# Two attention layers, channel mixing and a routed expert feed-forward layer

A Trainium2 kernel in raw Bass, and a series of changes to it. Each change is traced through the code, then its result is given.

Each engine runs its own hand-written queue, and semaphores alone order the queues. The first attention and the channel mixing run over 18 slots. The second attention runs over 16 units of four heads, with most of the remaining small products placed beside it by `BESIDE1`, and a 16-step expert pipeline follows. PSUM banks have names (S0 to S3, T0, T1, A and M). `jobs_in_order` lists the named jobs that use them and `placed` numbers each job within its place, so that `claim`, `arrived`, `filled`, `emptied` and `copied` are waits on and increments of one full and one free counter per place. In the second attention VectorE takes row maxima of query-major scores `LEAD` heads ahead, PE turns the negated maxima into rows that ScalarE copies into `qst`, and ScalarE exponentiates the key-major scores that PE builds from the mask bias, the keys and those rows.

## The inputs

The reference program's inputs, by name, type and shape:

~~~text
x: float32 [4, 256, 128]
ctx_1024: float32 [4, 512, 128]
mask_BxSxS2_bf1: bool [4, 256, 512]
mask_Bx1xSxS2_ik1: int32 [4, 1, 256, 512]
L0_xattn_Wq: float32 [128, 128]
L0_xattn_Wkv: float32 [128, 256]
L0_xattn_Wo: float32 [128, 128]
L0_ffn_W_r: float32 [128, 128]
L0_ffn_W_k: float32 [128, 128]
L0_ffn_W_v: float32 [128, 128]
L0_ffn_mu_r: float32 [128]
L0_ffn_mu_k: float32 [128]
L1_xattn_wQ_w: float32 [128, 128]
L1_xattn_wQ_b: float32 [128]
L1_xattn_wK_w: float32 [128, 128]
L1_xattn_wK_b: float32 [128]
L1_xattn_wV_w: float32 [128, 128]
L1_xattn_wV_b: float32 [128]
L1_xattn_wO_w: float32 [128, 128]
L1_xattn_wO_b: float32 [128]
L1_ffn_router_w: float32 [8, 128]
L1_ffn_gate_w: float32 [8, 352, 128]
L1_ffn_up_w: float32 [8, 352, 128]
L1_ffn_down_w: float32 [8, 128, 352]
~~~

## The kernel

This version passes the check below. Parts that the changes do not touch are left out, as marked.

~~~python
import concourse.bass as bass
from concourse import mybir
from contextlib import ExitStack
F32 = mybir.dt.float32
BF16 = mybir.dt.bfloat16
I32 = mybir.dt.int32
U32 = mybir.dt.uint32
ALU = mybir.AluOpType
ACT = mybir.ActivationFunctionType
AX_X = mybir.AxisListType.X
P = 128
B, SQ, SK, D = 4, 256, 512, 128
QT, KT = SQ // P, SK // P
TILES = B * QT
TOK = B * SQ
H0, D0 = 2, 64
H1, D1 = 16, 8
SPLIT = 3
ROWS = SPLIT * SPLIT * D1
GH = 4
GROUPS = H1 // GH
UNITS = B * GROUPS
MROWS = 2 * GH
R = MROWS + ROWS
E, I = 8, 352
ITILES = [(0, 128), (128, 128), (256, 96)]
HALF = P // 2
PHASE_BATCHES = (range(B // 2), range(B // 2, B))
PHASE_TOK = tuple(SQ * len(bs) for bs in PHASE_BATCHES)
PHASE_STEPS = tuple((E + (n - E) // HALF + 1) // 2 for n in PHASE_TOK)
PHASE_AT = (0, PHASE_STEPS[0])
STEPS = sum(PHASE_STEPS)
BIN_HALVES = tuple(n // HALF for n in PHASE_TOK)
BINS_ROWS = tuple(HALF * (E * n + 2 * k - n) for n, k in zip(BIN_HALVES, PHASE_STEPS))
EXPERT = 2 * I + 3 * D
STAGES = 7
STAGES_SOONER = 3
BIG = float(2 ** 32)
EPS = 1e-5
VW = D1 + 1
ROW = 2 * D + 1
NO_TOKEN = 1 << 20
YBUFS = 8
W_SIZES = [("Wq0", 128), ("Wk0", 128), ("Wv0", 128), ("Wo0", 256), ("Wr", 128), ("Wk", 128), ("Wv", 128),
           ("wQ", 128), ("wK", 128), ("wV", 128), ("wO", 128), ("router", E), ("mu_r", 1), ("mu_k", 1),
           ("bQ", 1), ("bK", 1), ("bV", 128), ("bO", 128)]
W_FIRST = 3 * 128
C_SIZES = [("ident", 128), ("tri", 128), ("rank8", 64), ("floor8", 64), ("thresholds", E * BIN_HALVES[0]), ("upto", 64), ("bins", QT * E),
           ("ids", TILES), ("row0", PHASE_STEPS[0]), ("slot_tile", 2 * PHASE_STEPS[0] * E)]
C_FIRST = 128
# ... lines 51 to 56 left out
WCOL, WTOT = columns(W_SIZES)
CCOL, CTOT = columns(C_SIZES)
N0 = B * H0 * QT
SLOTS = N0 + 2
PLACE = {name: "A" for name in ("lnT", "q", "PV", "l2T", "rr", "vv", "l3T", "wO", "nT", "lg")}
PLACE |= {name: "M" for name in ("k0_", "wo", "kk", "fm", "oT", "pos", "Q")}
PLACE |= {name: "T" for name in ("v0_", "K", "V")}
MOVED = {}
AHEAD = 2
EARLY_AT = {"Q": 13, "parts": 13, "n0": -7, "q": -5, "k0_": -5, "PV": 5, "kk": 9, "wo": 6, "s2": 6, "n2": 7, "fm": 8, "n3": 12, "l2T": 8}
LATE_AT = {"k2": 9, "V": 4, "l3T": 12, "s0": -8, "rr": 9, "lnT": -6, "v0_": 2, "vv": 11, "s3": 11, "K": 3}
def beside0(offsets, extra):
    out = {u: list(extra.get(u, ())) for u in range(SLOTS)}
    for name, at in offsets.items():
        for b in range(AHEAD if at < 0 else 0, B):
            if 0 <= 4 * b + at < SLOTS:
                out[4 * b + at].append((name, b))
    return out
EARLY0 = beside0(EARLY_AT, {2: [("mix", 0)]})
LATE0 = beside0(LATE_AT, {5: [("c1k", 0)], 7: [("c1", 0)], 9: [("c1k", 1)], 10: [("c1", 1)], 13: [("c1k", 2), ("c1", 2)],
                          14: [("c1k", 3), ("c1", 3)]})
FIRST_Q = {15: (0, 4), 16: (4, 8), 17: (8, 12)}
LEAD = 6
BINS_FILLED_AT = {(2, 0): 0, (8, 0): 1}
BESIDE1 = {
    (0, 0): [("wo", 3)], (0, 1): [("s2", 3)], (0, 2): [("vv", 2)],
    (1, 0): [("s3", 2), ("n2", 3)], (1, 1): [("n3", 2)], (1, 2): [("l3T", 2)], (1, 3): [("l2T", 3)],
    (2, 1): [("Q", 2)], (2, 2): [("rr", 3)],
    (3, 0): [("parts", 2)], (3, 1): [("kk", 3)],
# ... lines 86 to 93 left out
}
BESIDE2 = {(0, 0): [("oT", 3)], (0, 2): [("wO", 3), ("s4", 3)], (1, 0): [("n4", 3)], (1, 2): [("nT", 3)], (2, 0): [("lg", 3), ("hot", 3)],
           (2, 2): [("pos", 3)], (3, 0): [("tabA", 1)], (3, 2): [("tabB", 1)]}
ROWS_SOONER = PHASE_STEPS[0]
ROWS_IN_AT = {4: (8, 9), 5: (10,), 6: (11, 12), 7: (13,), 8: (14,), 9: (15,)}
def experts_parts():
    return [(s, part) for s in range(-2, STEPS + 1) for part in range(3)]
def phase_of(b):
    return b // len(PHASE_BATCHES[0])
def scores_at(u):
    return (u + 4, u + 5) if u % 2 == 0 and u + 4 < N0 else ()
def jobs_in_order():
    jobs = [("lnT0", "A"), ("k0_0", "M"), ("q0", "A")] + [(f"S{v}", f"S{v}") for v in range(4)]
    jobs += [("lnT1", "A"), ("k0_1", "M"), ("q1", "A")]
    for u in range(SLOTS):
        jobs += [(f"S{v}", f"S{v % 4}") for v in scores_at(u)]
        jobs += [(f"{n}{b}", PLACE[n]) for n, b in EARLY0[u] if n in PLACE]
        if u < N0:
            jobs.append((f"T{u}", f"T{u % 2}"))
        jobs += [(f"{n}{b}", PLACE[n].replace("T", f"T{(u + 1) % 2}")) for n, b in LATE0[u] if n in PLACE]
        jobs += [(f"QS{n}", f"S{n % 4}") for n in range(*FIRST_Q.get(u, (0, 0)))]
    jobs.append(("X0", "M"))
    for u in range(UNITS):
        for j in range(GH):
            if j == 0 and u >= 1:
                jobs.append((f"W{u - 1}", "A"))
            if j == 2 and u + 1 < UNITS:
                jobs.append((f"X{u + 1}", "M"))
            if j == 3 and u >= 1:
                jobs.append((f"O{u - 1}", "M"))
            jobs += [(f"{n}{b}", MOVED.get((n, b), PLACE[n])) for n, b in BESIDE1.get((u, j), []) if n in PLACE]
    jobs += [(f"W{UNITS - 1}", "A"), (f"O{UNITS - 1}", "M")]
    for at in experts_parts():
        jobs += [(f"{n}{b}", "M") for n, b in BESIDE2.get(at, []) if n in PLACE]
    return jobs
def placed(jobs):
    used, out = {}, {}
    for name, at in jobs:
        out[name] = (at, used.get(at, 0))
        used[at] = used.get(at, 0) + 1
    return out, used
JOBS, JOBS_AT = placed(jobs_in_order())
# ... lines 136 to 143 left out
NORM = {name: k + 1 for k, name in enumerate(norms_in_order())}
SCALED_BY_POOL = {("n3", 2), ("n2", 3), ("n3", 3), ("n4", 0), ("n4", 1), ("n4", 2)}
NORM_OF = {"n0": "s0", "n2": "s2", "n3": "s3", "n4": "s4"}
def build(nc, x_d, ctxT_d, m0_d, m1_d, m1k_d, w_d, moe_d, c_d, sel_d, out_d):
    scrK = nc.dram_tensor("k_parts_dram", (B, SPLIT, P, SK), BF16, kind="Internal").ap()
    scrQ = nc.dram_tensor("q_parts_dram", (B, SPLIT, P, SQ), BF16, kind="Internal").ap()
    bins_d = [nc.dram_tensor(f"binned{ph}_dram", (n, ROW), F32, kind="Internal").ap() for ph, n in enumerate(BINS_ROWS)]
    with ExitStack() as ctx:
        def sb(name, shape, dt=F32):
            return ctx.enter_context(nc.sbuf_tensor(name, shape, dt))[:]
        def sem(name):
            return ctx.enter_context(nc.semaphore(name))
        ps = ctx.enter_context(nc.psum_tensor("banks", [P, 8, 512], F32))[:]
        PLACES = {f"S{k}": ps[:, k, :] for k in range(4)} | {f"T{k}": ps[:, 4 + k, :] for k in range(2)}
        PLACES |= {"A": ps[:, 6, :], "M": ps[:, 7, :]}
        k_raw = sb("k_region", [P, 16384])
        q_raw = sb("q_region", [P, 8192])
        p_raw = sb("p_region", [P, 8192])
        c_raw = sb("ctx_region", [P, 2048])
        m0b = sb("mask0_bias", [P, TILES * SK], BF16)
        m1b = sb("mask1_bias", [P, TILES, SK], BF16)
        m1kb = sb("mask1_bias_by_key", [P, B * KT, SQ], BF16)
        v1 = sb("values1", [P, B * KT, H1, VW])
        junk = sb("scores_unused", [P, 2, SK], BF16)
# ... lines 168 to 188 left out
        omu = sb("one_minus_mu", [P, 2])
        mn0 = sb("min0", [P, N0])
        den0 = sb("sum0", [P, N0])
        rd0 = sb("inv_sum0", [P, N0])
        mx1 = sb("max1", [P, 2, QT, GH])
        nm1 = sb("neg_max1_parts", [P, 2, QT, 2, GH], BF16)
        rden = sb("inv_sum1", [P, 2, QT, GH])
        def W(name):
            return w[:, WCOL[name][0]:WCOL[name][1]]
        def C(name):
            return cst[:, CCOL[name][0]:CCOL[name][1]]
        def x(t):
            return row[:, t, D:2 * D]
        def ln(t):
            return row[:, t, 0:D]
# ... lines 204 to 243 left out
        ln0_done, ln2_done, ln3_done, ln4_done = sem("ln0_done"), sem("ln2_done"), sem("ln3_done"), sem("ln4_done")
        dve_step = sem("dve_step")
        half_set, var_ready, rstd_ready = sem("half_set"), sem("var_ready"), sem("rstd_ready")
        m0_conv, m1_conv, m1k_conv = sem("m0_conv"), sem("m1_conv"), sem("m1k_conv")
        exp0 = sem("exp0")
        k_part, k_split, k_wr = sem("k_part"), sem("k_split"), sem("k_wr")
        q_split, q_wr = sem("q_split"), sem("q_wr")
        k_in = [sem(f"k_in{b}") for b in range(B)]
        q_in = [sem(f"q_in{b}") for b in range(B)]
        kact_done = sem("kact_done")
        xb_done = sem("xb_done")
        vones = sem("values_ones")
        nm_hi, rd_done = sem("neg_max1_high"), sem("inv_sum1_done")
        sq_ready, sq_used = sem("score_q_ready"), sem("score_q_used")
        negmax1 = sem("negmax1")
        st_ready, exp1 = sem("score_k_ready"), sem("exp1")
        moe_w_in, blank_set, ids_set = sem("moe_w_in"), sem("blank_set"), sem("ids_set")
        bins_blank = [sem(f"bins_blank{ph}") for ph in range(2)]
        staged = [sem(f"staged{r}") for r in range(STAGES)]
        onehot_done, slot_done, experts_done = sem("onehot_done"), sem("slot_done"), sem("experts_done")
        rows_done = sem("rows_done")
# ... lines 265 to 271 left out
        def bank(job):
            return PLACES[JOBS[job][0]]
        def half(job):
            return bank(job)[:, 0:SQ]
        def claim(eng, job):
            k, before = JOBS[job]
            if before:
                eng.wait_ge(free[k], before)
        def arrived(eng, job):
            k, before = JOBS[job]
            eng.wait_ge(full[k], before + 1)
        def filled(ins, job):
            ins.then_inc(full[JOBS[job][0]], 1)
        def emptied(ins, job):
            ins.then_inc(free[JOBS[job][0]], 1)
        def copied(eng, job):
            k, before = JOBS[job]
            eng.wait_ge(free[k], before + 1)
        def pipeline(step, first=-2, end=STEPS + 1):
            for s in range(first, end):
                step(s, s % 2, lambda n: 0 <= n < STEPS)
        @block.sync
        def _(sp):
            def rows_of(b):
                return x_d.rearrange("(t p) c -> p t c", p=P)[:, QT * b:QT * (b + 1), :]
            def context(b):
                sp.dma_start(c_raw[:, b * SK:(b + 1) * SK], ctxT_d[:, b * SK:(b + 1) * SK]).then_inc(ctx_in[b], 16)
            sp.dma_start(row[:, 0:QT, D:2 * D], rows_of(0)).then_inc(x_in[0], 16)
            sp.dma_start(ident, c_d[:, 0:C_FIRST]).then_inc(ident_in, 16)
# ... lines 301 to 311 left out
            def keys_out(b):
                sp.wait_ge(k_split, b + 1)
                sp.dma_start(scrK[b].rearrange("i p n -> p i n"), k_parts[:, b % 2, :, :]).then_inc(k_wr, 16)
            def keys_back(b):
                sp.wait_ge(k_wr, 16 * (b + 1))
                sp.dma_start(k_raw[0:MROWS, b * 4096:(b + 1) * 4096].rearrange("p (u n) -> p u n", u=GROUPS),
                             sel_d[0:MROWS, :].unsqueeze(1).broadcast_to([MROWS, GROUPS, GH * SK // 2])).then_inc(k_in[b], 16)
                sp.dma_start(kst[MROWS:R, b * H1 * SK:(b + 1) * H1 * SK],
                             scrK[b].rearrange("i (d h) n -> (i d) (h n)", h=H1).unsqueeze(1)
                             .broadcast_to([SPLIT * D1, SPLIT, H1 * SK])).then_inc(k_in[b], 16)
            def queries_out(b):
                sp.dma_start(q_raw[0:MROWS, b * 2048:(b + 1) * 2048].rearrange("p (u n) -> p u n", u=2),
                             sel_d[MROWS:2 * MROWS, :].unsqueeze(1).broadcast_to([MROWS, 2, 1024])).then_inc(q_in[b], 16)
                sp.wait_ge(q_split, b + 1)
                sp.dma_start(scrQ[b].rearrange("j p n -> p j n"), q_parts).then_inc(q_wr, 16)
# ... lines 327 to 343 left out
            queries_out(1)
            sp.wait_ge(m1k_conv, B)
            keys_back(3)
            queries_out(2)
            queries_out(3)
            sp.wait_ge(st_ready, 2 * GROUPS * GH)
            sp.dma_start(moe_w[:, 0:7 * EXPERT], moe_d[:, 0:7 * EXPERT]).then_inc(moe_w_in, 16)
            sp.wait_ge(st_ready, 3 * GROUPS * GH)
            sp.dma_start(moe_w[:, 7 * EXPERT:], moe_d[:, 7 * EXPERT:]).then_inc(moe_w_in, 16)
            second = {}
# ... lines 354 to 360 left out
            def weights_in(s):
                if s >= STAGES:
                    sp.wait_ge(y_ready, s - STAGES + 1)
                sp.dma_start(stage[:, s % STAGES, :], moe_d[:, bass.ds(second[s] * EXPERT, EXPERT)]).then_inc(staged[s % STAGES], 16)
# ... lines 365 to 368 left out
            whose(0, range(STAGES_SOONER, PHASE_STEPS[0]))
            sp.wait_ge(st_ready, UNITS * GH)
            for s in range(STAGES_SOONER, PHASE_STEPS[0]):
                weights_in(s)
# ... lines 373 to 381 left out
        def _(pool):
            g = nc.gpsimd
            def inverse_root(what, b):
                pool.wait_ge(var_ready, NORM[what, b])
                ts = slice(QT * b, QT * (b + 1))
                g.tensor_tensor(rstd[:, ts], veps[:, ts], mhalf[:, ts], ALU.pow).then_inc(rstd_ready, 1)
                kind = {"s2": "n2", "s3": "n3", "s4": "n4"}.get(what)
                if (kind, b) in SCALED_BY_POOL:
                    pool.wait_ge(rstd_ready, NORM[what, b])
                    for t in range(QT * b, QT * (b + 1)):
                        last = g.tensor_scalar(ln(t), x(t), mv[:, t, 0:1], rstd[:, t:t + 1], ALU.subtract, ALU.mult)
                    last.then_inc({"n2": ln2_done, "n3": ln3_done, "n4": ln4_done}[kind], 1)
            def mask0(t):
                c = slice(t * SK, (t + 1) * SK)
                pool.wait_ge(m0_in[t // QT], 16)
                g.tensor_scalar(m0b[:, c], m0u[:, c], 1.0, -3.4e38, ALU.subtract, ALU.mult).then_inc(m0_conv, 1)
            def split_keys(b):
                f, p = k_rest, k_parts[:, b % 2]
                copied(pool, f"K{b}")
                if b >= 2:
                    pool.wait_ge(k_wr, 16 * (b - 1))
                g.tensor_copy(p[:, 0, :], f).then_inc(k_part, 1)
                pool.wait_ge(k_part, 3 * b + 1)
                g.tensor_tensor(f, f, p[:, 0, :], ALU.subtract).then_inc(k_part, 1)
                pool.wait_ge(k_part, 3 * b + 2)
                g.tensor_copy(p[:, 1, :], f).then_inc(k_part, 1)
                pool.wait_ge(k_part, 3 * b + 3)
                g.tensor_tensor(p[:, 2, :], f, p[:, 1, :], ALU.subtract).then_inc(k_split, 1)
            def output_bias(b):
                pool.wait_ge(w_in, 16)
                pool.wait_ge(ln3_done, b + 1)
                xs = row[:, QT * b:QT * (b + 1), D:2 * D]
                g.tensor_tensor(xs, xs, W("bO").unsqueeze(1).broadcast_to([P, QT, D]), ALU.add).then_inc(xb_done, 1)
            g.memset(mhalf, -0.5).then_inc(half_set, 1)
            g.memset(ln2T[:, 0:1], 0.0).then_inc(row0_set, 1)
            g.memset(onesB, 1.0).then_inc(ones_set, 1)
            pool.wait_ge(half_set, 1)
            inverse_root("s0", 0)
            g.memset(v1[:, :, :, D1], 1.0).then_inc(vones, 1)
            pool.wait_ge(ident_in, 16)
            g.tensor_copy(identB, ident).then_inc(const_bf, 1)
            inverse_root("s0", 1)
            mask0(2)
            mask0(3)
            inverse_root("s0", 2)
            mask0(4)
            pool.wait_ge(c_in, 16)
            g.tensor_copy(triB, C("tri")).then_inc(tri_set, 1)
            g.tensor_copy(binsB, C("bins")).then_inc(tri_set, 1)
# ... lines 431 to 441 left out
            output_bias(0)
            inverse_root("s2", 2)
            inverse_root("s3", 1)
            split_keys(3)
            output_bias(1)
            copied(pool, f"V{B - 1}")
            g.memset(blank[:, 0:2 * D], 0.0).then_inc(blank_set, 1)
            g.memset(blank[:, 2 * D:ROW].bitcast(I32), NO_TOKEN).then_inc(blank_set, 1)
            inverse_root("s2", 3)
            inverse_root("s3", 2)
            output_bias(2)
            inverse_root("s3", 3)
            output_bias(3)
            def scatter(b):
                pool.wait_ge(ln4_done, b + 1)
                pool.wait_ge(slot_done, b + 1)
                pool.wait_ge(bins_blank[phase_of(b)], 16)
                for t in range(QT * b, QT * (b + 1)):
                    g.indirect_dma_start(bins_d[phase_of(b)], bass.IndirectOffsetOnAxis(ap=slot_u[:, t:t + 1], axis=0),
                                         row[:, t, :], None).then_inc(scattered, 16)
            def rows_in(s):
                ph = 0 if s < PHASE_AT[1] else 1
                pool.wait_ge(rows_done, 2 * (ph + 1))
                pool.wait_ge(scattered, 16 * QT * (PHASE_BATCHES[ph][-1] + 1))
                g.indirect_dma_start(gin[:, s, :], None, bins_d[ph], bass.IndirectOffsetOnAxis(ap=row_at[:, s:s + 1], axis=0))\
                    .then_inc(gin_in[s], 16)
            pool.wait_ge(ids_set, 1)
            for b in PHASE_BATCHES[0]:
                inverse_root("s4", b)
                scatter(b)
            inverse_root("s4", 2)
            for s in range(ROWS_SOONER // 2):
                rows_in(s)
            scatter(2)
            for s in range(ROWS_SOONER // 2, ROWS_SOONER):
                rows_in(s)
            def step(s, par, there):
                for n in ROWS_IN_AT.get(s, ()):
                    rows_in(n)
                for kind, b in BESIDE2.get((s, 0), []) + BESIDE2.get((s, 1), []) + BESIDE2.get((s, 2), []):
                    if kind == "s4":
                        inverse_root(kind, b)
                    if kind == "pos":
                        scatter(b)
                if there(s - 1):
                    pool.wait_ge(gin_in[s - 1], 16)
                    pool.wait_ge(y_copied, s)
                    g.indirect_dma_start(out_d, bass.IndirectOffsetOnAxis(ap=gin[:, s - 1, 2 * D:ROW].bitcast(U32), axis=0),
                                         yo[:, (s - 1) % YBUFS, :], None, bounds_check=TOK - 1, oob_is_err=False)\
                        .then_inc(out_done[(s - 1) % YBUFS], 16)
            pipeline(step)
        @block.scalar
        def _(act):
            a = nc.scalar
            def masks_in(b):
                act.dma_start(m0u[:, b * QT * SK:(b + 1) * QT * SK], m0_d[:, b * QT * SK:(b + 1) * QT * SK]).then_inc(m0_in[b], 16)
            def tokens(b):
                return slice(b * SQ, (b + 1) * SQ)
            def beside(kind, b):
                job = f"{kind}{b}"
                if kind == "lnT":
                    arrived(act, job)
                    emptied(a.activation(lnT[:, tokens(b)], half(job), ACT.Copy), job)
                if kind == "q":
                    arrived(act, job)
                    emptied(a.activation(q0T[:, tokens(b)], half(job), ACT.Copy, scale=-float(D0) ** -0.5), job)
                if kind == "k0_":
                    arrived(act, job)
                    emptied(a.activation(k0T[:, b * SK:(b + 1) * SK], bank(job), ACT.Copy), job)
                if kind == "v0_":
                    arrived(act, job)
                    emptied(a.activation(v0[:, b * KT:(b + 1) * KT, :], bank(job).rearrange("p (t c) -> p t c", t=KT), ACT.Copy), job)
                if kind == "K":
                    arrived(act, job)
                    if b >= 1:
                        act.wait_ge(k_split, b)
                    emptied(a.activation(k_rest, bank(job), ACT.Identity, bias=W("bK")), job)
                if kind == "l2T":
                    arrived(act, job)
                    act.wait_ge(row0_set, 1)
                    emptied(a.activation(ln2T[:, 1:SQ + 1], half(job), ACT.Copy), job)
                if kind == "PV":
                    arrived(act, job)
                    emptied(a.activation(lnT[:, tokens(b)], half(job), ACT.Copy), job)
                if kind == "kk":
                    arrived(act, job)
                    if b >= 1:
                        arrived(act, f"vv{b - 1}")
                    emptied(a.activation(kact, half(job), ACT.Relu), job)
                if kind == "rr":
                    arrived(act, job)
                    emptied(a.activation(gate, half(job).rearrange("p (t c) -> p t c", t=QT), ACT.Tanh, scale=0.5), job)
                if kind == "l3T":
                    arrived(act, job)
                    emptied(a.activation(ln3T, half(job), ACT.Copy), job)
                if kind == "oT":
                    arrived(act, job)
                    emptied(a.activation(lnT[:, tokens(b)], half(job), ACT.Copy), job)
                if kind == "nT":
                    arrived(act, job)
                    emptied(a.activation(n3T[:, tokens(b)], half(job), ACT.Copy), job)
# ... lines 543 to 564 left out
                    weights0_by_key(u - 1)
                for kind, b in EARLY0[u] + LATE0[u]:
                    beside(kind, b)
            def minus_max_rows(u):
                arrived(act, f"X{u}")
                src = half(f"X{u}")[:, 0:P].bitcast(BF16)[0:MROWS, :]
                dst = qst[0:MROWS, u * GH * SQ:(u + 1) * GH * SQ].rearrange("p (j q) -> p j q", j=GH)
                emptied(a.activation(dst, src.unsqueeze(1).broadcast_to([MROWS, GH, SQ]), ACT.Copy), f"X{u}")
            def copy_out(u):
                arrived(act, f"W{u}")
                if u >= 2:
                    arrived(act, f"O{u - 2}")
                emptied(a.activation(osb[:, u % 2, :], half(f"W{u}"), ACT.Copy), f"W{u}")
            def exps(u, j):
                n = 4 * u + j
                act.wait_ge(st_ready, n + 1)
                if j == 0 and u >= 2:
                    arrived(act, f"W{u - 2}")
                c = 2 * (j % 2)
                a.activation(pt[:, u % 2, j, :, :].rearrange("p (c t) q -> p c (t q)", c=2), ps[:, c:c + 2, :],
                             ACT.Exp, scale=float(D1) ** -0.5).then_inc(exp1, 1)
            minus_max_rows(0)
            for u in range(UNITS):
                for j in range(GH):
                    if j == 2 and u >= 1:
                        copy_out(u - 1)
                    if (u, j) in BINS_FILLED_AT:
                        ph = BINS_FILLED_AT[u, j]
                        act.wait_ge(blank_set, 2)
                        act.dma_start(bins_d[ph].rearrange("(s p) c -> p s c", p=P),
                                      blank.unsqueeze(1).broadcast_to([P, BINS_ROWS[ph] // P, ROW])).then_inc(bins_blank[ph], 16)
                    exps(u, j)
                    if j == 2 and u + 1 < UNITS:
                        minus_max_rows(u + 1)
                    for kind, b in BESIDE1.get((u, j), []):
                        beside(kind, b)
            def step(s, par, there):
                nxt = par ^ 1
                if there(s + 1):
                    act.wait_ge(gu_ready, s + 2)
                    if s >= 1:
                        act.wait_ge(h_done, s)
                    a.activation(eg[:, nxt, :], ps[:, 4 - 2 * nxt, 0:I], ACT.Tanh, scale=0.5).then_inc(eg_done, 1)
                if there(s + 2):
                    act.wait_ge(gT_ready, s + 3)
                    if s >= 0:
                        act.wait_ge(gu_ready, s + 1)
                    a.activation(ginT[:, par, :], ps[:, 0, 0:P], ACT.Copy).then_inc(gT_copied, 1)
                for kind, b in BESIDE2.get((s, 0), []):
                    beside(kind, b)
                if there(s):
                    act.wait_ge(hT_ready, s + 1)
                    if s >= 2:
                        act.wait_ge(y_ready, s - 1)
                    for n, (c, rows) in enumerate(ITILES):
                        last = a.activation(hT[0:rows, par, n * P:(n + 1) * P], ps[0:rows, 1, n * P:(n + 1) * P], ACT.Copy,
                                            scale=0.5)
                    last.then_inc(hT_copied, 1)
                for kind, b in BESIDE2.get((s, 1), []) + BESIDE2.get((s, 2), []):
                    beside(kind, b)
# ... lines 625 to 628 left out
        def _(dve):
            v = nc.vector
            steps = [0]
            def chain(ins):
                steps[0] += 1
                ins.then_inc(dve_step, 1)
                dve.wait_ge(dve_step, steps[0])
# ... lines 636 to 648 left out
            def beside(kind, b):
# ... lines 650 to 702 left out
                if kind == "c1k":
                    dve.wait_ge(m1k_in, 16)
                    ks = slice(KT * b, KT * (b + 1))
                    v.tensor_scalar(m1kb[:, ks, :], m1ki[:, ks, :], 0.0, -BIG, ALU.is_equal, ALU.mult).then_inc(m1k_conv, 1)
                if kind == "fm":
                    arrived(dve, job)
# ... lines 709 to 739 left out
            def per_tile(c, b):
                return rt[:, c + QT * b:c + QT * (b + 1)]
            def alongside(ins):
                steps[0] += 1
                ins.then_inc(dve_step, 1)
# ... lines 745 to 828 left out
            def minus_maximum(u):
                par = u % 2
                if u >= 2:
                    arrived(dve, f"X{u - 2}")
                v.tensor_scalar(nm1[:, par, :, 0, :], mx1[:, par, :, :], -1.0, None, ALU.mult).then_inc(nm_hi, 1)
                dve.wait_ge(nm_hi, u + 1)
                v.scalar_tensor_tensor(nm1[:, par, :, 1, :], mx1[:, par, :, :], -1.0, nm1[:, par, :, 0, :],
                                       ALU.mult, ALU.subtract).then_inc(negmax1, 1)
            beside("s0", 0)
            dve.wait_ge(m0_in[0], 16)
# ... lines 839 to 854 left out
            def maxima(h):
# ... lines 856 to 858 left out
                for q in range(QT):
                    dve.wait_ge(sq_ready, 2 * (h - LEAD) + q + 1)
                    maximum(u, j, q, ps[:, 4 + q, :]).then_inc(sq_used, 1)
            def normalise(u):
                par, b, grp = u % 2, u // 4, u % 4
                arrived(dve, f"O{u}")
                src = half(f"O{u}").rearrange("p (q j c) -> p q j c", q=QT, j=GH)
                v.reciprocal(rden[:, par, :, :], src[:, :, :, D1]).then_inc(rd_done, 1)
                dve.wait_ge(rd_done, u + 1)
                dst = otok[:, QT * b:QT * (b + 1), grp * 32:(grp + 1) * 32].rearrange("p q (j d) -> p q j d", j=GH)
                emptied(v.tensor_tensor(dst, src[:, :, :, 0:D1], rden[:, par, :, :].unsqueeze(3).broadcast_to([P, QT, GH, D1]),
                                        ALU.mult), f"O{u}")
            copied(dve, f"QS{2 * LEAD - 2}")
            copied(dve, f"QS{2 * LEAD - 1}")
            for u in range(UNITS):
                for j in range(GH):
                    h = GH * u + j + LEAD
                    if h < GH * UNITS:
                        maxima(h)
                    if h % GH == GH - 1 and h < GH * UNITS:
                        dve.wait_ge(sq_used, 2 * (h - LEAD + 1))
                        minus_maximum(h // GH)
                    if j == 0 and u >= 2:
                        normalise(u - 2)
                    for kind, b in BESIDE1.get((u, j), []):
                        beside(kind, b)
            normalise(UNITS - 2)
            def step(s, par, there):
                nxt = par ^ 1
                for kind, b in BESIDE2.get((s, 0), []):
                    beside(kind, b)
                if there(s + 1):
                    dve.wait_ge(eg_done, s + 2)
                    v.scalar_tensor_tensor(eg[:, nxt, :], eg[:, nxt, :], 1.0, ps[:, 4 - 2 * nxt, 0:I], ALU.add, ALU.mult)\
                        .then_inc(silu_done, 1)
                    if s >= 1:
                        dve.wait_ge(hT_ready, s)
                    dve.wait_ge(silu_done, s + 2)
                    v.tensor_tensor(hh[:, nxt, :], ps[:, 5 - 2 * nxt, 0:I], eg[:, nxt, :], ALU.mult).then_inc(h_done, 1)
                for kind, b in BESIDE2.get((s, 1), []):
                    beside(kind, b)
                if there(s - 1):
                    dve.wait_ge(y_ready, s)
                    if s - 1 >= YBUFS:
                        dve.wait_ge(out_done[(s - 1) % YBUFS], 16 * ((s - 1) // YBUFS))
                    v.tensor_tensor(yo[:, (s - 1) % YBUFS, :], ps[:, 6, 0:P], gin[:, s - 1, D:2 * D], ALU.add).then_inc(y_copied, 1)
                for kind, b in BESIDE2.get((s, 2), []):
                    beside(kind, b)
# ... lines 907 to 910 left out
        def _(pe):
            m = nc.tensor
            def transposes(job, src, n):
                for t in range(n):
                    last = m.transpose(bank(job)[:, t * P:(t + 1) * P], src(t), ident)
                filled(last, job)
            def by_token(job, src, weight):
                for t in range(QT):
                    last = m.matmul(bank(job)[:, t * P:(t + 1) * P], src(t), W(weight), start=True, stop=True)
                filled(last, job)
            def at(b, t):
                return slice(b * SQ + t * P, b * SQ + (t + 1) * P)
            def context(b):
                pe.wait_ge(ctx_in[b], 16)
                return c_raw[:, b * SK:(b + 1) * SK]
# ... lines 926 to 930 left out
            def beside(kind, b):
# ... lines 932 to 986 left out
                if kind == "fm":
                    pe.wait_ge(m1k_conv, b + 1)
                    pe.wait_ge(ones_set, 1)
                    for t in range(KT):
# ... lines 991 to 1028 left out
            def scores0(u):
# ... lines 1030 to 1035 left out
                filled(m.matmul(bank(job), q0T[r, at(b, q)], k0T[r, b * SK:(b + 1) * SK], start=True, stop=True), job)
            def score_q(u, j, q, out):
                return m.matmul(out, qst[0:R, (u * GH + j) * SQ + q * P:(u * GH + j) * SQ + (q + 1) * P],
                                kst[0:R, (u * GH + j) * SK:(u * GH + j + 1) * SK], start=True, stop=True)
            def batch_in(b):
                pe.wait_ge(k_in[b], 32)
                pe.wait_ge(q_in[b], 64)
# ... lines 1043 to 1052 left out
            for u in range(SLOTS):
# ... lines 1054 to 1061 left out
                for kind, b in LATE0[u]:
                    beside(kind, b)
                for n in range(*FIRST_Q.get(u, (0, 0))):
                    if n == 0:
                        batch_in(0)
                    claim(pe, f"QS{n}")
                    filled(score_q(n // 8, n % 8 // 2, n % 2, bank(f"QS{n}")), f"QS{n}")
            def scores_q(h):
                u, j = h // GH, h % GH
                if u % 4 == 0 and j == 0:
                    batch_in(u // 4)
                for q in range(QT):
                    n = 2 * (h - LEAD) + q
                    if n >= 2:
                        pe.wait_ge(sq_used, n - 1)
                    else:
                        copied(pe, ("K", "V")[q] + str(B - 1))
                    score_q(u, j, q, ps[:, 4 + q, :]).then_inc(sq_ready, 1)
            def scores_k(u, j):
                b, n = u // 4, 4 * u + j
                if j == 0:
                    copied(pe, f"X{u}")
                if u % 4 == 0 and j == 0:
                    pe.wait_ge(m1k_conv, b + 1)
                if n >= 2:
                    pe.wait_ge(exp1, n - 1)
                else:
                    for c in range(2):
                        copied(pe, f"QS{2 * LEAD - 4 + 2 * n + c}")
                first = 2 * (j % 2)
                for c in range(2):
                    for half in range(2):
                        r = slice(64 * half, 64 * (half + 1))
                        o = slice(64 * (half ^ c), 64 * ((half ^ c) + 1))
                        m.matmul(ps[o, first + c, :], identB[r, r], m1kb[r, b * KT + 2 * c:b * KT + 2 * c + 2, :].rearrange("p t q -> p (t q)"),
                                 start=True, stop=False, skip_group_check=True)
                for c in range(2):
                    for t in range(2):
                        k = (u * GH + j) * SK + (2 * c + t) * P
                        last = m.matmul(ps[:, first + c, t * SQ:(t + 1) * SQ], kst[0:R, k:k + P],
                                        qst[0:R, (u * GH + j) * SQ:(u * GH + j + 1) * SQ], start=False, stop=True, skip_group_check=True)
                last.then_inc(st_ready, 1)
            def weigh(u, half_of_keys):
                b = u // 4
                if half_of_keys == 0:
                    claim(pe, f"W{u}")
                    pe.wait_ge(exp1, 4 * (u + 1))
                    if u % 4 == 0:
                        copied(pe, f"V{b}")
                for t in range(2 * half_of_keys, 2 * half_of_keys + 2):
                    for j in range(GH):
                        last = m.matmul(half(f"W{u}")[32 * j:32 * j + VW, :], v1[:, b * KT + t, u % 4 * GH + j, :], pt[:, u % 2, j, t, :],
                                        start=t == 0, stop=t == KT - 1)
                if half_of_keys == 1:
                    filled(last, f"W{u}")
            def turn_max(u):
                claim(pe, f"X{u}")
                pe.wait_ge(negmax1, u + 1)
                out = half(f"X{u}")[:, 0:P].bitcast(BF16)
                for q in range(QT):
                    last = m.transpose(out[0:MROWS, q * P:(q + 1) * P], nm1[:, u % 2, q, :, :].rearrange("p a j -> p (a j)"), identB)
                filled(last, f"X{u}")
            def turn_out(u):
                claim(pe, f"O{u}")
                copied(pe, f"W{u}")
                transposes(f"O{u}", lambda q: osb[:, u % 2, q * P:(q + 1) * P], QT)
            turn_max(0)
            for u in range(UNITS):
                for j in range(GH):
                    if GH * u + j + LEAD < GH * UNITS:
                        scores_q(GH * u + j + LEAD)
                    scores_k(u, j)
                    if j == 0 and u >= 1:
                        weigh(u - 1, 0)
                    if j == 1 and u >= 1:
                        weigh(u - 1, 1)
                    if j == 2 and u + 1 < UNITS:
                        turn_max(u + 1)
                    if j == 3 and u >= 1:
                        turn_out(u - 1)
                    for kind, b in BESIDE1.get((u, j), []):
                        beside(kind, b)
            pe.wait_ge(moe_w_in, 32)
# ... lines 1145 to 1157 left out
            def step(s, par, there):
                nxt = par ^ 1
                if there(s + 1):
                    load_expert(s + 1)
                    pe.wait_ge(gT_copied, s + 2)
                    pe.wait_ge(staged[(s + 1) % STAGES], 16 * ((s + 1) // STAGES + 1))
                    if s >= 1:
                        pe.wait_ge(h_done, s)
                    for k in range(2):
                        first, second = (half_weights(s + 1, r, k * I, I) for r in range(2))
                        m.matmul(ps[0:HALF, 4 + k - 2 * nxt, 0:I], ginT[:, nxt, 0:HALF], first, start=True, stop=True)
                        last = m.matmul(ps[HALF:P, 4 + k - 2 * nxt, 0:I], ginT[:, nxt, HALF:P], second, start=True, stop=True)
                    last.then_inc(gu_ready, 1)
                if there(s + 2):
                    if s >= -1:
                        pe.wait_ge(gT_copied, s + 2)
                    pe.wait_ge(gin_in[s + 2], 16)
                    m.transpose(ps[:, 0, 0:P], gin[:, s + 2, 0:D], ident)\
                        .then_inc(gT_ready, 1)
                for kind, b in BESIDE2.get((s, 0), []):
                    beside(kind, b)
                if there(s):
                    pe.wait_ge(h_done, s + 1)
                    if s >= 1:
                        pe.wait_ge(hT_copied, s)
                    for n, (c, rows) in enumerate(ITILES):
                        last = m.transpose(ps[0:rows, 1, n * P:(n + 1) * P], hh[:, par, c:c + rows], ident)
                    last.then_inc(hT_ready, 1)
                for kind, b in BESIDE2.get((s, 1), []):
                    beside(kind, b)
                if there(s - 1):
                    pe.wait_ge(hT_copied, s)
                    if s >= 2:
                        pe.wait_ge(y_copied, s - 1)
                    for n, (_, rows) in enumerate(ITILES):
                        first, second = (half_weights(s - 1, r, 2 * I + n * D, D) for r in range(2))
                        c = n * P + HALF
                        m.matmul(ps[0:HALF, 6, 0:P], hT[0:rows, nxt, c - HALF:c], first[0:rows], start=n == 0, stop=n == 2)
                        last = m.matmul(ps[HALF:P, 6, 0:P], hT[0:rows, nxt, c:c + HALF], second[0:rows], start=n == 0, stop=n == 2)
                    last.then_inc(y_ready, 1)
                for kind, b in BESIDE2.get((s, 2), []):
                    beside(kind, b)
            pe.wait_ge(exp1, UNITS * GH - 1)
            pipeline(step, -2, 0)
            weigh(UNITS - 1, 0)
# ... lines 1203 to 1205 left out
def kernel(**inputs):
# ... lines 1207 to 1210 left out
    def by_dim(t):
        return t.reshape(t.shape[0], H1, D1).transpose(0, 2, 1).reshape(t.shape[0], D)
    def col(t):
        return t.reshape(D, 1)
# ... lines 1215 to 1230 left out
    def put(name, value):
        const[:, CCOL[name][0]:CCOL[name][1]] = np.asarray(value, np.float32).reshape(-1, CCOL[name][1] - CCOL[name][0])
# ... lines 1233 to 1235 left out
    put("rank8", np.tile(E - e, TILES))
    put("floor8", np.tile(0.5 * (e == E - 1), TILES))
    put("thresholds", np.tile(HALF * np.arange(BIN_HALVES[0]), E))
    put("upto", e[None, :] <= e[:, None])
    put("bins", np.tile(PHASE_TOK[0] // P * e, QT))
# ... lines 1241 to 1247 left out
    def rows(t):
        return np.ascontiguousarray(t.reshape(TILES, P, SK).transpose(1, 0, 2)).reshape(P, TILES * SK)
    experts = np.zeros((D, E, EXPERT), np.float32)
    experts[:, :, 0:I] = a["L1_ffn_gate_w"].transpose(2, 0, 1)
    experts[:, :, I:2 * I] = a["L1_ffn_up_w"].transpose(2, 0, 1)
    for n, (at, size) in enumerate(ITILES):
        experts[0:size, :, 2 * I + n * D:2 * I + (n + 1) * D] = a["L1_ffn_down_w"][:, :, at:at + size].transpose(2, 0, 1)
    m1 = a["mask_Bx1xSxS2_ik1"].reshape(B, SQ, SK)
    by_key = m1.transpose(0, 2, 1).reshape(B, KT, 2, P // 2, SQ).copy()
    by_key[:, KT // 2:] = by_key[:, KT // 2:, ::-1]
    arrays = {
        "x_dram": a["x"].reshape(TOK, D),
        "ctxT_dram": a["ctx_1024"].reshape(B * SK, D).T,
        "mask0_dram": rows(a["mask_BxSxS2_bf1"].view(np.uint8)),
        "mask1_dram": rows(m1).reshape(P, TILES, SK),
        "mask1k_dram": by_key.reshape(B * KT, P, SQ).transpose(1, 0, 2),
        "weights_dram": weights,
        "experts_dram": experts.reshape(D, E * EXPERT),
# ... lines 1266 to 1270 left out
    args = [nc.dram_tensor(k, t.shape, mybir.dt.from_np(t.dtype), kind="ExternalInput").ap() for k, t in arrays.items()]
    out = nc.dram_tensor("out_dram", (TOK, D), F32, kind="ExternalOutput").ap()
# ... lines 1273 to 1276 left out
~~~

## The check

Each version is built for the chip and then run in the instruction-level simulator with its race detector on. The run must end, and the outputs must be finite and agree with the reference within bounds. A version can fail by a data race (a PSUM bank conflict among them), a semaphore race, a deadlock, NaN or inf, wrong values, a read of memory that it has not written, or a refusal by the build. The simulator fills memory that was never written with NaN and refuses most reads of bytes that still belong to an earlier tile.

## Change 1, to the kernel above

~~~diff
--- before.py
+++ after.py
@@ -75,8 +75,8 @@
 EARLY0 = beside0(EARLY_AT, {2: [("mix", 0)]})
 LATE0 = beside0(LATE_AT, {5: [("c1k", 0)], 7: [("c1", 0)], 9: [("c1k", 1)], 10: [("c1", 1)], 13: [("c1k", 2), ("c1", 2)],
                           14: [("c1k", 3), ("c1", 3)]})
-FIRST_Q = {15: (0, 4), 16: (4, 8), 17: (8, 12)}
-LEAD = 6
+FIRST_Q = {15: (0, 4), 16: (4, 9), 17: (9, 14)}
+LEAD = 7
 BINS_FILLED_AT = {(2, 0): 0, (8, 0): 1}
 BESIDE1 = {
     (0, 0): [("wo", 3)], (0, 1): [("s2", 3)], (0, 2): [("vv", 2)],
@@ -117,7 +117,7 @@
         for j in range(GH):
             if j == 0 and u >= 1:
                 jobs.append((f"W{u - 1}", "A"))
-            if j == 2 and u + 1 < UNITS:
+            if j == 1 and u + 1 < UNITS:
                 jobs.append((f"X{u + 1}", "M"))
             if j == 3 and u >= 1:
                 jobs.append((f"O{u - 1}", "M"))
@@ -192,6 +192,7 @@
         rd0 = sb("inv_sum0", [P, N0])
         mx1 = sb("max1", [P, 2, QT, GH])
         nm1 = sb("neg_max1_parts", [P, 2, QT, 2, GH], BF16)
+        nmrow = sb("neg_max1_rows", [MROWS, 2, SQ], BF16)
         rden = sb("inv_sum1", [P, 2, QT, GH])
         def W(name):
             return w[:, WCOL[name][0]:WCOL[name][1]]
@@ -255,7 +256,7 @@
         vones = sem("values_ones")
         nm_hi, rd_done = sem("neg_max1_high"), sem("inv_sum1_done")
         sq_ready, sq_used = sem("score_q_ready"), sem("score_q_used")
-        negmax1 = sem("negmax1")
+        negmax1, rows_in_q = sem("negmax1"), sem("neg_max_rows_in")
         st_ready, exp1 = sem("score_k_ready"), sem("exp1")
         moe_w_in, blank_set, ids_set = sem("moe_w_in"), sem("blank_set"), sem("ids_set")
         bins_blank = [sem(f"bins_blank{ph}") for ph in range(2)]
@@ -568,8 +569,13 @@
             def minus_max_rows(u):
                 arrived(act, f"X{u}")
                 src = half(f"X{u}")[:, 0:P].bitcast(BF16)[0:MROWS, :]
-                dst = qst[0:MROWS, u * GH * SQ:(u + 1) * GH * SQ].rearrange("p (j q) -> p j q", j=GH)
-                emptied(a.activation(dst, src.unsqueeze(1).broadcast_to([MROWS, GH, SQ]), ACT.Copy), f"X{u}")
+                if u >= 2:
+                    act.wait_ge(rows_in_q, 16 * (u - 1))
+                emptied(a.activation(nmrow[:, u % 2, :], src, ACT.Copy), f"X{u}")
+            def minus_max_to_heads(u):
+                copied(act, f"X{u}")
+                act.dma_start(qst[0:MROWS, u * GH * SQ:(u + 1) * GH * SQ].rearrange("p (j q) -> p j q", j=GH),
+                              nmrow[:, u % 2, :].unsqueeze(1).broadcast_to([MROWS, GH, SQ])).then_inc(rows_in_q, 16)
             def copy_out(u):
                 arrived(act, f"W{u}")
                 if u >= 2:
@@ -584,6 +590,7 @@
                 a.activation(pt[:, u % 2, j, :, :].rearrange("p (c t) q -> p c (t q)", c=2), ps[:, c:c + 2, :],
                              ACT.Exp, scale=float(D1) ** -0.5).then_inc(exp1, 1)
             minus_max_rows(0)
+            minus_max_to_heads(0)
             for u in range(UNITS):
                 for j in range(GH):
                     if j == 2 and u >= 1:
@@ -594,8 +601,9 @@
                         act.dma_start(bins_d[ph].rearrange("(s p) c -> p s c", p=P),
                                       blank.unsqueeze(1).broadcast_to([P, BINS_ROWS[ph] // P, ROW])).then_inc(bins_blank[ph], 16)
                     exps(u, j)
-                    if j == 2 and u + 1 < UNITS:
+                    if j == 1 and u + 1 < UNITS:
                         minus_max_rows(u + 1)
+                        minus_max_to_heads(u + 1)
                     for kind, b in BESIDE1.get((u, j), []):
                         beside(kind, b)
             def step(s, par, there):
@@ -1080,7 +1088,7 @@
             def scores_k(u, j):
                 b, n = u // 4, 4 * u + j
                 if j == 0:
-                    copied(pe, f"X{u}")
+                    pe.wait_ge(rows_in_q, 16 * (u + 1))
                 if u % 4 == 0 and j == 0:
                     pe.wait_ge(m1k_conv, b + 1)
                 if n >= 2:
@@ -1135,7 +1143,7 @@
                         weigh(u - 1, 0)
                     if j == 1 and u >= 1:
                         weigh(u - 1, 1)
-                    if j == 2 and u + 1 < UNITS:
+                    if j == 1 and u + 1 < UNITS:
                         turn_max(u + 1)
                     if j == 3 and u >= 1:
                         turn_out(u - 1)
~~~

The change raises LEAD to 7, moves the turn of each next unit's maxima to j == 1, and spreads the rows to the heads by a DMA from nmrow. Two things are to be checked: whether the QS jobs that scores_k waits for at n < 2 are the last ones in the banks it overwrites, and whether rows_in_q orders each DMA against nmrow's reuse and the reads of qst.

A job `QS{n}` sits in `S{n % 4}`, and `FIRST_Q` now issues QS0 to QS13, so the last jobs of banks 0, 1, 2 and 3 are QS12, QS13, QS10 and QS11. With `LEAD` at 7, `copied(pe, f"QS{2 * LEAD - 4 + 2 * n + c}")` names QS10 and QS11 at n = 0. Head (0, 0) has `first` = 0 and writes `ps[o, first + c, :]`, banks 0 and 1.

PE's other waits do not reach QS12. Its `claim` counts QS8 out of bank 0, `scores_q(7)` waits for K3 and V3, listed earlier, and `rows_in_q` at 16 follows from unit 0's maxima, QS0 to QS7. VectorE's read of QS12 in bank 0 is therefore unordered against PE's first mask matmul. The Trainium skill's page "PSUM — Partial Sum Buffer" calls that pairing a collision.

For `rows_in_q`, `scores_k(u, 0)` waits for 16(u + 1) before PE turns X{u+1}. One DMA is in flight at a time, so `nmrow` and `qst` are ordered. The race is on bank 0, at the first head.

Verdict: it fails with a data race.

Result: the version failed with a data race.

~~~text
PsumBankConflict: PSUM bank conflict (core 0): PE WRITE(banks) and the earlier DVE READ(banks) both use PSUM bank 0, partitions 0-31, and nothing orders them: the earlier instruction is DVE instruction #176 and engine PE is only synchronized with DVE instructions through #175. Two engines may not access one 2048-byte PSUM bank within the same 32-partition quadrant at the same time, reads included and whether or not their bytes overlap (here partitions 0-127 on DVE and 0-63 on PE): the bank is one single-ported RAM per partition and the hardware does not arbitrate. On trn2 the NEFF runs to completion and NRT reports TRAINIUM_NC_ERROR_TYPE_PSUM_COLLISION (NRT_EXEC_COMPLETED_WITH_ERR, code 1004), a colliding read can return corrupted data and a colliding Activation or DVE write is mostly dropped; measured for every pairing of a PE write, an Activation read or write and a DVE read or write in one block, clean across quadrants and across banks. Order the two with a semaphore wait, or put them on different banks. (neuron-cc's scheduler fences such pairs, in a pass concourse does not run; Tile serializes the accesses to each PSUM bank.)
[cut]
~~~

## Change 2, to the kernel above

~~~diff
--- before.py
+++ after.py
@@ -115,7 +115,7 @@
     jobs.append(("X0", "M"))
     for u in range(UNITS):
         for j in range(GH):
-            if j == 0 and u >= 1:
+            if j == 1 and u >= 1:
                 jobs.append((f"W{u - 1}", "A"))
             if j == 2 and u + 1 < UNITS:
                 jobs.append((f"X{u + 1}", "M"))
@@ -192,6 +192,7 @@
         rd0 = sb("inv_sum0", [P, N0])
         mx1 = sb("max1", [P, 2, QT, GH])
         nm1 = sb("neg_max1_parts", [P, 2, QT, 2, GH], BF16)
+        nmrow = sb("neg_max1_rows", [MROWS, 2, SQ], BF16)
         rden = sb("inv_sum1", [P, 2, QT, GH])
         def W(name):
             return w[:, WCOL[name][0]:WCOL[name][1]]
@@ -255,7 +256,7 @@
         vones = sem("values_ones")
         nm_hi, rd_done = sem("neg_max1_high"), sem("inv_sum1_done")
         sq_ready, sq_used = sem("score_q_ready"), sem("score_q_used")
-        negmax1 = sem("negmax1")
+        negmax1, rows_in_q = sem("negmax1"), sem("neg_max_rows_in")
         st_ready, exp1 = sem("score_k_ready"), sem("exp1")
         moe_w_in, blank_set, ids_set = sem("moe_w_in"), sem("blank_set"), sem("ids_set")
         bins_blank = [sem(f"bins_blank{ph}") for ph in range(2)]
@@ -568,8 +569,13 @@
             def minus_max_rows(u):
                 arrived(act, f"X{u}")
                 src = half(f"X{u}")[:, 0:P].bitcast(BF16)[0:MROWS, :]
-                dst = qst[0:MROWS, u * GH * SQ:(u + 1) * GH * SQ].rearrange("p (j q) -> p j q", j=GH)
-                emptied(a.activation(dst, src.unsqueeze(1).broadcast_to([MROWS, GH, SQ]), ACT.Copy), f"X{u}")
+                if u >= 2:
+                    act.wait_ge(rows_in_q, 16 * (u - 1))
+                emptied(a.activation(nmrow[:, u % 2, :], src, ACT.Copy), f"X{u}")
+            def minus_max_to_heads(u):
+                copied(act, f"X{u}")
+                act.dma_start(qst[0:MROWS, u * GH * SQ:(u + 1) * GH * SQ].rearrange("p (j q) -> p j q", j=GH),
+                              nmrow[:, u % 2, :].unsqueeze(1).broadcast_to([MROWS, GH, SQ])).then_inc(rows_in_q, 16)
             def copy_out(u):
                 arrived(act, f"W{u}")
                 if u >= 2:
@@ -584,6 +590,7 @@
                 a.activation(pt[:, u % 2, j, :, :].rearrange("p (c t) q -> p c (t q)", c=2), ps[:, c:c + 2, :],
                              ACT.Exp, scale=float(D1) ** -0.5).then_inc(exp1, 1)
             minus_max_rows(0)
+            minus_max_to_heads(0)
             for u in range(UNITS):
                 for j in range(GH):
                     if j == 2 and u >= 1:
@@ -596,6 +603,7 @@
                     exps(u, j)
                     if j == 2 and u + 1 < UNITS:
                         minus_max_rows(u + 1)
+                        minus_max_to_heads(u + 1)
                     for kind, b in BESIDE1.get((u, j), []):
                         beside(kind, b)
             def step(s, par, there):
@@ -1080,7 +1088,7 @@
             def scores_k(u, j):
                 b, n = u // 4, 4 * u + j
                 if j == 0:
-                    copied(pe, f"X{u}")
+                    pe.wait_ge(rows_in_q, 16 * (u + 1))
                 if u % 4 == 0 and j == 0:
                     pe.wait_ge(m1k_conv, b + 1)
                 if n >= 2:
~~~

The change places each W job at j == 1 in the job list, and brings the negated maxima into qst through nmrow and a DMA counted by rows_in_q. Two things are to be checked: whether the order of A jobs in JOBS agrees with the order in which weigh and beside claim that bank, and whether rows_in_q covers both the reuse of nmrow and the reads of qst in scores_k.

PE claims `W{u-1}` in `weigh(u - 1, 0)` at j == 0, ahead of `beside` for (u, 0), and fills it in `weigh(u - 1, 1)` at j == 1. In the kernel above the list has W{u-1} ahead of any A job of (u, 0). Such a job's `claim` would wait for W{u-1} to be emptied while the same PE queue had yet to fill it. The kernel above passes, so (u, 0) holds no A job for u >= 1. Listing W{u-1} at j == 1, ahead of that part's row, leaves every A number as it was.

`copied(act, f"X{u}")` holds each DMA until `nmrow` is written. `scores_k(u, 0)` waits for 16(u + 1), and `turn_max(u + 1)` follows it on PE at j == 2. X{u+1} therefore reaches ScalarE only after DMAs 0 to u have landed.

With one DMA in flight, counts cannot mix as the Trainium skill's page "DMA: Bandwidth & Descriptors" warns. The wait for 16(u - 1) frees the slot, and 16(u + 1) covers the reads of `qst`.

Verdict: it passes the check.

Result: the version passed the check.

## Change 3, to the kernel above

This one passes the check and is taken as given; a later change starts from it.

~~~diff
--- before.py
+++ after.py
@@ -61,7 +61,7 @@
 PLACE = {name: "A" for name in ("lnT", "q", "PV", "l2T", "rr", "vv", "l3T", "wO", "nT", "lg")}
 PLACE |= {name: "M" for name in ("k0_", "wo", "kk", "fm", "oT", "pos", "Q")}
 PLACE |= {name: "T" for name in ("v0_", "K", "V")}
-MOVED = {}
+MOVED = {("l2T", 3): "M", ("wO", 0): "M", ("lg", 0): "M", ("lg", 1): "M", ("lg", 2): "M"}
 AHEAD = 2
 EARLY_AT = {"Q": 13, "parts": 13, "n0": -7, "q": -5, "k0_": -5, "PV": 5, "kk": 9, "wo": 6, "s2": 6, "n2": 7, "fm": 8, "n3": 12, "l2T": 8}
 LATE_AT = {"k2": 9, "V": 4, "l3T": 12, "s0": -8, "rr": 9, "lnT": -6, "v0_": 2, "vv": 11, "s3": 11, "K": 3}
@@ -115,14 +115,14 @@
     jobs.append(("X0", "M"))
     for u in range(UNITS):
         for j in range(GH):
-            if j == 0 and u >= 1:
+            if j == 1 and u >= 1:
                 jobs.append((f"W{u - 1}", "A"))
             if j == 2 and u + 1 < UNITS:
                 jobs.append((f"X{u + 1}", "M"))
             if j == 3 and u >= 1:
-                jobs.append((f"O{u - 1}", "M"))
+                jobs.append((f"O{u - 1}", "A"))
             jobs += [(f"{n}{b}", MOVED.get((n, b), PLACE[n])) for n, b in BESIDE1.get((u, j), []) if n in PLACE]
-    jobs += [(f"W{UNITS - 1}", "A"), (f"O{UNITS - 1}", "M")]
+    jobs += [(f"W{UNITS - 1}", "A"), (f"O{UNITS - 1}", "A")]
     for at in experts_parts():
         jobs += [(f"{n}{b}", "M") for n, b in BESIDE2.get(at, []) if n in PLACE]
     return jobs
@@ -1066,41 +1066,37 @@
                         batch_in(0)
                     claim(pe, f"QS{n}")
                     filled(score_q(n // 8, n % 8 // 2, n % 2, bank(f"QS{n}")), f"QS{n}")
-            def scores_q(h):
+            def scores_q(h, q):
                 u, j = h // GH, h % GH
-                if u % 4 == 0 and j == 0:
+                if h >= GH * UNITS:
+                    return
+                if u % 4 == 0 and j == 0 and q == 0:
                     batch_in(u // 4)
-                for q in range(QT):
-                    n = 2 * (h - LEAD) + q
-                    if n >= 2:
-                        pe.wait_ge(sq_used, n - 1)
-                    else:
-                        copied(pe, ("K", "V")[q] + str(B - 1))
-                    score_q(u, j, q, ps[:, 4 + q, :]).then_inc(sq_ready, 1)
-            def scores_k(u, j):
+                n = 2 * (h - LEAD) + q
+                if n >= 2:
+                    pe.wait_ge(sq_used, n - 1)
+                else:
+                    copied(pe, ("K", "V")[q] + str(B - 1))
+                score_q(u, j, q, ps[:, 4 + q, :]).then_inc(sq_ready, 1)
+            def scores_k(u, j, c):
                 b, n = u // 4, 4 * u + j
-                if j == 0:
+                if j == 0 and c == 0:
                     copied(pe, f"X{u}")
-                if u % 4 == 0 and j == 0:
+                if u % 4 == 0 and j == 0 and c == 0:
                     pe.wait_ge(m1k_conv, b + 1)
-                if n >= 2:
+                if n < 2:
+                    copied(pe, f"QS{2 * LEAD - 4 + 2 * n + c}")
+                elif c == 0:
                     pe.wait_ge(exp1, n - 1)
-                else:
-                    for c in range(2):
-                        copied(pe, f"QS{2 * LEAD - 4 + 2 * n + c}")
-                first = 2 * (j % 2)
-                for c in range(2):
-                    for half in range(2):
-                        r = slice(64 * half, 64 * (half + 1))
-                        o = slice(64 * (half ^ c), 64 * ((half ^ c) + 1))
-                        m.matmul(ps[o, first + c, :], identB[r, r], m1kb[r, b * KT + 2 * c:b * KT + 2 * c + 2, :].rearrange("p t q -> p (t q)"),
-                                 start=True, stop=False, skip_group_check=True)
-                for c in range(2):
-                    for t in range(2):
-                        k = (u * GH + j) * SK + (2 * c + t) * P
-                        last = m.matmul(ps[:, first + c, t * SQ:(t + 1) * SQ], kst[0:R, k:k + P],
-                                        qst[0:R, (u * GH + j) * SQ:(u * GH + j + 1) * SQ], start=False, stop=True, skip_group_check=True)
-                last.then_inc(st_ready, 1)
+                out = ps[:, 2 * (j % 2) + c, :]
+                m.matmul(out, identB, m1kb[:, b * KT + 2 * c:b * KT + 2 * c + 2, :].rearrange("p t q -> p (t q)"),
+                         start=True, stop=False, skip_group_check=True)
+                for t in range(2):
+                    k = (u * GH + j) * SK + (2 * c + t) * P
+                    last = m.matmul(out[:, t * SQ:(t + 1) * SQ], kst[0:R, k:k + P],
+                                    qst[0:R, (u * GH + j) * SQ:(u * GH + j + 1) * SQ], start=False, stop=True, skip_group_check=True)
+                if c == 1:
+                    last.then_inc(st_ready, 1)
             def weigh(u, half_of_keys):
                 b = u // 4
                 if half_of_keys == 0:
@@ -1128,13 +1124,17 @@
             turn_max(0)
             for u in range(UNITS):
                 for j in range(GH):
-                    if GH * u + j + LEAD < GH * UNITS:
-                        scores_q(GH * u + j + LEAD)
-                    scores_k(u, j)
-                    if j == 0 and u >= 1:
+                    h = GH * u + j + LEAD
+                    scores_q(h, 0)
+                    scores_k(u, j, 0)
+                    if j == 1 and u >= 1:
+                        scores_k(u, j, 1)
+                        scores_q(h, 1)
                         weigh(u - 1, 0)
-                    if j == 1 and u >= 1:
                         weigh(u - 1, 1)
+                    else:
+                        scores_q(h, 1)
+                        scores_k(u, j, 1)
                     if j == 2 and u + 1 < UNITS:
                         turn_max(u + 1)
                     if j == 3 and u >= 1:
@@ -1253,8 +1253,7 @@
     for n, (at, size) in enumerate(ITILES):
         experts[0:size, :, 2 * I + n * D:2 * I + (n + 1) * D] = a["L1_ffn_down_w"][:, :, at:at + size].transpose(2, 0, 1)
     m1 = a["mask_Bx1xSxS2_ik1"].reshape(B, SQ, SK)
-    by_key = m1.transpose(0, 2, 1).reshape(B, KT, 2, P // 2, SQ).copy()
-    by_key[:, KT // 2:] = by_key[:, KT // 2:, ::-1]
+    by_key = m1.transpose(0, 2, 1)
     arrays = {
         "x_dram": a["x"].reshape(TOK, D),
         "ctxT_dram": a["ctx_1024"].reshape(B * SK, D).T,
~~~

## Change 4, on top of change 3

~~~diff
--- before.py
+++ after.py
@@ -61,7 +61,7 @@
 PLACE = {name: "A" for name in ("lnT", "q", "PV", "l2T", "rr", "vv", "l3T", "wO", "nT", "lg")}
 PLACE |= {name: "M" for name in ("k0_", "wo", "kk", "fm", "oT", "pos", "Q")}
 PLACE |= {name: "T" for name in ("v0_", "K", "V")}
-MOVED = {("l2T", 3): "M", ("wO", 0): "M", ("lg", 0): "M", ("lg", 1): "M", ("lg", 2): "M"}
+MOVED = {}
 AHEAD = 2
 EARLY_AT = {"Q": 13, "parts": 13, "n0": -7, "q": -5, "k0_": -5, "PV": 5, "kk": 9, "wo": 6, "s2": 6, "n2": 7, "fm": 8, "n3": 12, "l2T": 8}
 LATE_AT = {"k2": 9, "V": 4, "l3T": 12, "s0": -8, "rr": 9, "lnT": -6, "v0_": 2, "vv": 11, "s3": 11, "K": 3}
@@ -116,13 +116,13 @@
     for u in range(UNITS):
         for j in range(GH):
             if j == 1 and u >= 1:
-                jobs.append((f"W{u - 1}", "A"))
+                jobs.append((f"W{u - 1}", "W"))
             if j == 2 and u + 1 < UNITS:
                 jobs.append((f"X{u + 1}", "M"))
             if j == 3 and u >= 1:
-                jobs.append((f"O{u - 1}", "A"))
+                jobs.append((f"O{u - 1}", "O"))
             jobs += [(f"{n}{b}", MOVED.get((n, b), PLACE[n])) for n, b in BESIDE1.get((u, j), []) if n in PLACE]
-    jobs += [(f"W{UNITS - 1}", "A"), (f"O{UNITS - 1}", "A")]
+    jobs += [(f"W{UNITS - 1}", "W"), (f"O{UNITS - 1}", "O")]
     for at in experts_parts():
         jobs += [(f"{n}{b}", "M") for n, b in BESIDE2.get(at, []) if n in PLACE]
     return jobs
@@ -155,7 +155,7 @@
             return ctx.enter_context(nc.semaphore(name))
         ps = ctx.enter_context(nc.psum_tensor("banks", [P, 8, 512], F32))[:]
         PLACES = {f"S{k}": ps[:, k, :] for k in range(4)} | {f"T{k}": ps[:, 4 + k, :] for k in range(2)}
-        PLACES |= {"A": ps[:, 6, :], "M": ps[:, 7, :]}
+        PLACES |= {"A": ps[:, 6, 0:SQ], "O": ps[:, 6, SQ:2 * SQ], "M": ps[:, 7, :], "W": ps[:, 7, SQ:2 * SQ]}
         k_raw = sb("k_region", [P, 16384])
         q_raw = sb("q_region", [P, 8192])
         p_raw = sb("p_region", [P, 8192])
@@ -878,7 +878,7 @@
                     if h % GH == GH - 1 and h < GH * UNITS:
                         dve.wait_ge(sq_used, 2 * (h - LEAD + 1))
                         minus_maximum(h // GH)
-                    if j == 0 and u >= 2:
+                    if j == 1 and u >= 2:
                         normalise(u - 2)
                     for kind, b in BESIDE1.get((u, j), []):
                         beside(kind, b)
~~~

The change gives the W and O jobs their own half banks and counters beside M and A, empties MOVED, and runs normalise(u - 2) at j == 1. Two things are to be checked: whether the BESIDE1 work at (u, 0) can finish before normalise(u - 2) has run, and whether M and W jobs, now counted apart, leave each other's data in bank 7 intact.

A and M jobs wait on their own counters, and the only free counter that `normalise(u - 2)` now raises is O's. No `claim` of an A or M job at (u, 0) counts an O job, so none of these bank waits needs `normalise(u - 2)`. That call also starts only at u = 2.

Place M is `ps[:, 7, :]` and place W is `ps[:, 7, SQ:2 * SQ]`, the same bank under two counters. PE fills W0 at (1, 1), and ScalarE reads it in `copy_out(0)` at (1, 2), after `exps(1, 1)`, which has index 5. At (1, 2) PE's `scores_k` waits for `exp1` at 5, covering indices 0 to 4. `claim(pe, "X2")` then counts M jobs only, the latest being X1 from (0, 2), and `negmax1` comes from VectorE.

PE may therefore transpose X2 into columns from 0 of bank 7 while ScalarE reads columns from 256. The bytes stay apart, but the PSUM page of the Trainium skill makes bank and quadrant the unit of collision. A and O share bank 6 likewise, but O0 is first filled later, at (1, 3).

Verdict: it fails with a data race.

Result: the version failed with a data race.

~~~text
PsumBankConflict: PSUM bank conflict (core 0): PE WRITE(banks) and the earlier Activation READ(banks) both use PSUM bank 7, partitions 0-31, and nothing orders them: the earlier instruction is Activation instruction #80 and engine PE is only synchronized with Activation instructions through #78. Two engines may not access one 2048-byte PSUM bank within the same 32-partition quadrant at the same time, reads included and whether or not their bytes overlap (here partitions 0-127 on Activation and 0-7 on PE): the bank is one single-ported RAM per partition and the hardware does not arbitrate. On trn2 the NEFF runs to completion and NRT reports TRAINIUM_NC_ERROR_TYPE_PSUM_COLLISION (NRT_EXEC_COMPLETED_WITH_ERR, code 1004), a colliding read can return corrupted data and a colliding Activation or DVE write is mostly dropped; measured for every pairing of a PE write, an Activation read or write and a DVE read or write in one block, clean across quadrants and across banks. Order the two with a semaphore wait, or put them on different banks. (neuron-cc's scheduler fences such pairs, in a pass concourse does not run; Tile serializes the accesses to each PSUM bank.)
[cut]
~~~

## Change 5, to the kernel above

~~~diff
--- before.py
+++ after.py
@@ -115,7 +115,7 @@
     jobs.append(("X0", "M"))
     for u in range(UNITS):
         for j in range(GH):
-            if j == 0 and u >= 1:
+            if j == 1 and u >= 1:
                 jobs.append((f"W{u - 1}", "A"))
             if j == 2 and u + 1 < UNITS:
                 jobs.append((f"X{u + 1}", "M"))
@@ -878,7 +878,7 @@
                     if h % GH == GH - 1 and h < GH * UNITS:
                         dve.wait_ge(sq_used, 2 * (h - LEAD + 1))
                         minus_maximum(h // GH)
-                    if j == 0 and u >= 2:
+                    if j == 1 and u >= 2:
                         normalise(u - 2)
                     for kind, b in BESIDE1.get((u, j), []):
                         beside(kind, b)
@@ -1253,8 +1253,7 @@
     for n, (at, size) in enumerate(ITILES):
         experts[0:size, :, 2 * I + n * D:2 * I + (n + 1) * D] = a["L1_ffn_down_w"][:, :, at:at + size].transpose(2, 0, 1)
     m1 = a["mask_Bx1xSxS2_ik1"].reshape(B, SQ, SK)
-    by_key = m1.transpose(0, 2, 1).reshape(B, KT, 2, P // 2, SQ).copy()
-    by_key[:, KT // 2:] = by_key[:, KT // 2:, ::-1]
+    by_key = m1.transpose(0, 2, 1)
     arrays = {
         "x_dram": a["x"].reshape(TOK, D),
         "ctxT_dram": a["ctx_1024"].reshape(B * SK, D).T,
~~~

The change lists each W job at j == 1, runs normalise(u - 2) at j == 1, and passes the by-key mask without exchanging its partition halves. Two things are to be checked: whether the PE work up to (u, 1) can proceed before normalise(u - 2) empties its O job, and whether scores_k adds each row of m1kb to the score row of the same key for both values of c.

O{u-2} is an M job, filled at (u - 1, 3) and emptied by `normalise(u - 2)` at VectorE's (u, 1), behind `maxima(4u + 7)`. Those maxima need `scores_q(4u + 7)`, which opens PE's (u, 1). X{u+1} claims M at j == 2. The printed rows have no M or A job at (2, 0) or (3, 0), and Q2 and kk3, at (2, 1) and (3, 1), come behind the scores. In these rows PE reaches those scores without waiting for the O job.

In `scores_k` the mask matmul reads rows `r = slice(64 * half, 64 * (half + 1))` and writes partitions `64 * (half ^ c)` onward. At c = 0 the rows stay in place. At c = 1 rows 0 to 63 of `m1kb` go to partitions 64 to 127, and the reverse.

The score matmul puts key (2c + t) * 128 + p on partition p. The host line `by_key[:, KT // 2:, ::-1]` had exchanged the partition halves of tiles 2 and 3 in advance, and it is gone. Key 320 now gets the bias of key 256, and so for every key from 256 to 511. Masked keys are weighed and allowed keys dropped, so the outputs are finite but wrong.

Verdict: it gives wrong values.

Result: the version gave wrong values.

~~~text
output 0 (4, 256, 128): relative error 1.526e-01 (under 2e-2 is asked for); farthest at (3, 82, 116): -7.331697940826416 for 19.46725845336914
~~~
